# A change to a kernel

A Trainium2 kernel in Tile for eight cores. Each change is traced through the code before it is run; then its result is given, and at the end why.

## The inputs

From the reference program:

~~~python
kernel_name = 'mk_xattn_ffn_d2_seqx_r8_50ddb7'
~~~

The reference program's inputs, by name, type and shape, before any split over the cores:

~~~text
x: bfloat16 [16, 256, 128]
ctx_512: bfloat16 [16, 64, 64]
L0_xattn_Wk: bfloat16 [128, 128]
L0_xattn_bk: bfloat16 [128]
L0_xattn_Wq: bfloat16 [128, 128]
L0_xattn_bq: bfloat16 [128]
L0_xattn_Wv: bfloat16 [128, 128]
L0_xattn_bv: bfloat16 [128]
L0_xattn_Wck: bfloat16 [64, 128]
L0_xattn_bck: bfloat16 [128]
L0_xattn_Wcq: bfloat16 [128, 128]
L0_xattn_bcq: bfloat16 [128]
L0_xattn_Wcv: bfloat16 [64, 128]
L0_xattn_bcv: bfloat16 [128]
L0_xattn_Wp: bfloat16 [128, 128]
L0_xattn_bp: bfloat16 [128]
L0_ffn_Wr: bfloat16 [128, 8]
L0_ffn_br: bfloat16 [8]
L0_ffn_W1: bfloat16 [8, 128, 128]
L0_ffn_b1: bfloat16 [8, 128]
L0_ffn_W2: bfloat16 [8, 128, 128]
L0_ffn_b2: bfloat16 [8, 128]
L1_xattn_Wq: bfloat16 [128, 128]
L1_xattn_bq: bfloat16 [128]
L1_xattn_Wk: bfloat16 [64, 128]
L1_xattn_bk: bfloat16 [128]
L1_xattn_Wv: bfloat16 [64, 128]
L1_xattn_bv: bfloat16 [128]
L1_ffn_wr: bfloat16 [8, 128]
L1_ffn_w1: bfloat16 [8, 128, 512]
L1_ffn_b1: bfloat16 [8, 512]
L1_ffn_w2: bfloat16 [8, 512, 128]
L1_ffn_b2: bfloat16 [8, 128]
~~~

## The kernel

This version passes the check below.

~~~python
import concourse.bass as bass
import concourse.tile as tile
from concourse import mybir
BF = mybir.dt.bfloat16
F32 = mybir.dt.float32
I32 = mybir.dt.int32
U32 = mybir.dt.uint32
ACT = mybir.ActivationFunctionType
ALU = mybir.AluOpType
AX = mybir.AxisListType
ENG = mybir.EngineType
SHARD = ("core_a", "core_b", "hbm")
GROUPS = [list(range(8))]
CAP = 1280.0
SC = float(1.0 / 8.0 ** 0.5)
def input_shard_spec():
    return {"x": (SHARD, None, None), "ctx_512": (SHARD, None, None)}
def kernel(tc, ins, outs):
    nc = tc.nc
    x, ctx = ins["x"], ins["ctx_512"]
    out = outs[0]
    pid = nc.partition_id()
    with (
        tc.tile_pool(name="const", bufs=1) as cp,
        tc.tile_pool(name="work", bufs=2) as wp,
        tc.tile_pool(name="prob", bufs=5) as pp,
        tc.tile_pool(name="hid", bufs=8) as hp_,
        tc.tile_pool(name="big", bufs=2, space=bass.MemoryType.PSUM) as pbig,
        tc.tile_pool(name="acc", bufs=1, space=bass.MemoryType.PSUM) as pacc,
        tc.tile_pool(name="misc", bufs=2, space=bass.MemoryType.PSUM) as pm,
        tc.manual_schedule(engines={ENG.Activation, ENG.Pool, ENG.SP, ENG.PE, ENG.DVE}),
    ):
        x_sb = cp.tile([128, 2, 2, 128], BF, name="x_sb")
        xv = x[:, :, :].rearrange("b (p t) d -> p b t d", t=2)
        def load(name, shape, src, eng):
            t = cp.tile(shape, BF, name=name)
            eng.dma_start(out=t[:], in_=src)
            return t
        def col(key, eng):
            return load("c_" + key, [128, 1], ins[key][:].unsqueeze(1), eng)
        def w0(key, eng, k=128):
            return load("w_" + key, [k, 128], ins["L0_xattn_" + key][:, :], eng)
        SP, AC, GP = nc.sync, nc.scalar, nc.gpsimd
        LNEXP = "natural_log_exp_and_others"
        nc.scalar.preload_act_table_set(LNEXP)
        SP.dma_start(out=x_sb[:], in_=xv)
        w = {}
        w["Wk"] = w0("Wk", AC)
        w["Wq"] = w0("Wq", SP)
        iot = cp.tile([128, 1], I32, name="iot")
        GP.iota(iot[:], pattern=[[0, 1]], base=0, channel_multiplier=1)
        bk = col("L0_xattn_bk", GP)
        ident = cp.tile([128, 128], BF, name="ident")
        GP.memset(ident[:], 0.0)
        GP.affine_select(out=ident[:], in_=ident[:], pattern=[[-1, 128]], compare_op=ALU.not_equal, fill=1.0, base=0, channel_multiplier=1)
        bq = col("L0_xattn_bq", GP)
        w["Wv"] = w0("Wv", SP)
        bvb = load("bvb", [128, 128], ins["L0_xattn_bv"][:].unsqueeze(0).to_broadcast([128, 128]), SP)
        ctx_sb = load("ctx_sb", [128, 64], ctx[:, :, :].rearrange("b k c -> (b k) c"), SP)
        w["Wck"] = w0("Wck", SP, 64)
        w["Wcq"] = w0("Wcq", SP)
        w["Wcv"] = w0("Wcv", SP, 64)
        bck = col("L0_xattn_bck", GP)
        bcq = col("L0_xattn_bcq", GP)
        bcvb = load("bcvb", [128, 128], ins["L0_xattn_bcv"][:].unsqueeze(0).to_broadcast([128, 128]), SP)
        w["Wp"] = w0("Wp", SP)
        bpb = load("bpb", [128, 128], ins["L0_xattn_bp"][:].unsqueeze(0).to_broadcast([128, 128]), SP)
        w1k = load("w1k", [64, 128], ins["L1_xattn_Wk"][:, :], SP)
        w1v = load("w1v", [64, 128], ins["L1_xattn_Wv"][:, :], SP)
        w1q = load("w1q", [128, 128], ins["L1_xattn_Wq"][:, :], SP)
        fWr = load("fWr", [128, 8], ins["L0_ffn_Wr"][:, :], SP)
        br_row = load("br_row", [1, 8], ins["L0_ffn_br"][:].unsqueeze(0), SP)
        fW1 = load("fW1", [128, 8, 128], ins["L0_ffn_W1"][:, :, :].rearrange("e d f -> d e f"), SP)
        fW2 = load("fW2", [128, 8, 128], ins["L0_ffn_W2"][:, :, :].rearrange("e f d -> f e d"), SP)
        wz = cp.tile([128, 512], BF, name="wz")
        nc.vector.memset(wz[:], 0.0)
        eps = cp.tile([128, 1], F32, name="eps")
        nc.vector.memset(eps[:], 1e-5)
        one1 = cp.tile([1, 1], F32, name="one1")
        nc.vector.memset(one1[:], 1.0)
        jm = cp.tile([128, 4], BF, name="jm")
        iof = cp.tile([128, 1], F32, name="iof")
        nc.vector.tensor_scalar(out=iot[:], in0=iot[:], scalar1=31, scalar2=None, op0=ALU.bitwise_and)
        nc.vector.tensor_scalar(out=iot[:], in0=iot[:], scalar1=3, scalar2=None, op0=ALU.arith_shift_right)
        nc.vector.tensor_copy(out=iof[:], in_=iot[:])
        for j in range(4):
            nc.vector.tensor_scalar(out=jm[:, j : j + 1], in0=iof[:], scalar1=float(j), scalar2=None, op0=ALU.is_equal)
        VS = []
        for b in range(2):
            t_ = cp.tile([128, 2, 16, 9], BF, name="VS%d" % b)
            nc.vector.memset(t_[:, :, :, 8:9], 1.0)
            VS.append(t_)
        VC = cp.tile([128, 2, 4, 2, 2, 9], BF, name="VC")
        GP.memset(VC[:], 0.0)
        for u in range(2):
            GP.memset(VC[64 * u : 64 * u + 64, :, :, :, u, 8:9], 1.0)
        h4s = []
        for b in range(2):
            t_ = cp.tile([128, 2, 128], BF, name="h4_%d" % b)
            nc.vector.memset(t_[:, :, 0:1], 1.0)
            h4s.append(t_)
        ones = cp.tile([128, 256], BF, name="ones")
        nc.vector.memset(ones[:], 1.0)
        def warm_in(dst, n):
            for _ in range(n):
                nc.tensor.matmul(dst, lhsT=wz[:, 0:128], rhs=wz[:, 0 : dst.shape[-1]], start=False, stop=True, skip_group_check=True)
        def evac(b, dst, src):
            if b == 0:
                nc.scalar.copy(dst, src)
            else:
                nc.vector.tensor_copy(out=dst, in_=src)
        def stats(src):
            st = wp.tile([128, 2, 6], F32, name="st")
            mv = wp.tile([128, 2, 2], F32, name="mv")
            for t in range(2):
                nc.vector.bn_stats(out=st[:, t, :], in_=src[:, t, :])
            for t in range(2):
                nc.vector.bn_aggr(out=mv[:, t, :], in_=st[:, t, :])
            return mv
        def rstd_(mv):
            lnv = wp.tile([128, 2], F32, name="lnv")
            rs = wp.tile([128, 2], F32, name="rstd")
            nc.scalar.activation(lnv[:], mv[:, :, 1], ACT.Ln, bias=eps[:])
            nc.scalar.activation(rs[:], lnv[:], ACT.Exp, scale=-0.5)
            return rs
        def normal(h, src, mv, rs, lo=0):
            for t in range(2):
                nc.vector.tensor_scalar(out=h[:, t, lo:], in0=src[:, t, lo:], scalar1=mv[:, t, 0:1], scalar2=rs[:, t : t + 1], op0=ALU.subtract, op1=ALU.mult)
        def transposes(h):
            tp = pm.tile([128, 2, 128], BF, name="m")
            for t in range(2):
                nc.tensor.transpose(tp[:, t, :], h[:, t, :], ident[:])
            return tp
        ctxT = cp.tile([64, 128], BF, name="ctxT")
        ctxD = cp.tile([64, 2, 2, 64], BF, name="ctxD")
        kcTm = cp.tile([128, 4, 128], BF, name="kcTm")
        def ctx_1():
            tp = pm.tile([128, 1024], BF, name="m")
            nc.tensor.transpose(tp[0:64, 0:128], ctx_sb[:], ident[:])
            nc.vector.tensor_copy(out=ctxT[:], in_=tp[0:64, 0:128])
            nc.vector.tensor_copy(out=ctxD[:], in_=ctxT[:].rearrange("c (b k) -> c b k", b=2).unsqueeze(2).to_broadcast([64, 2, 2, 64]))
        def ctx_2():
            mp = pm.tile([128, 512], F32, name="m")
            nc.tensor.matmul(mp[:, 0:128], lhsT=w["Wck"][:], rhs=ctxT[:], start=True, stop=True)
            kc = wp.tile([128, 128], BF, name="kc")
            nc.vector.tensor_scalar(out=kc[:], in0=mp[:, 0:128], scalar1=bck[:], scalar2=None, op0=ALU.add)
            for j in range(4):
                nc.vector.tensor_scalar(out=kcTm[:, j, :], in0=kc[:], scalar1=jm[:, j : j + 1], scalar2=None, op0=ALU.mult)
        def ctx_3():
            mp = pm.tile([128, 512], F32, name="m")
            for b in range(2):
                nc.tensor.matmul(mp[:, b * 128 : b * 128 + 128], lhsT=ctxD[:, b, :, :].rearrange("c u k -> c (u k)"), rhs=w["Wcv"][:], start=True, stop=True)
            for b in range(2):
                for u in range(2):
                    rr = slice(64 * u, 64 * u + 64)
                    nc.vector.tensor_tensor(
                        out=VC[rr, b, :, :, u, 0:8],
                        in0=mp[rr, b * 128 : b * 128 + 128].rearrange("p (g u j d) -> p g u j d", g=4, u=2, j=2)[:, :, u],
                        in1=bcvb[rr].rearrange("p (g u j d) -> p g u j d", g=4, u=2, j=2)[:, :, u],
                        op=ALU.add,
                    )
        def front_ln(b):
            xb = x_sb[:, b]
            mv = stats(xb)
            rs = rstd_(mv)
            h = wp.tile([128, 2, 128], BF, name="ha_")
            normal(h, xb, mv, rs)
            return h
        def front_t(b, h):
            tp = transposes(h)
            hT = wp.tile([128, 256], BF, name="hTa")
            nc.vector.tensor_copy(out=hT[:].rearrange("d (p t) -> d t p", t=2), in_=tp[:])
            return hT
        def front_kq(b, hT):
            mk = pm.tile([128, 512], F32, name="m")
            nc.tensor.matmul(mk[:, 0:256], lhsT=w["Wk"][:], rhs=hT[:], start=True, stop=True)
            mq = pm.tile([128, 512], F32, name="m")
            nc.tensor.matmul(mq[:, 0:256], lhsT=w["Wq"][:], rhs=hT[:], start=True, stop=True)
            kTm = wp.tile([128, 4, 256], BF, name="kTm")
            qT = wp.tile([128, 256], BF, name="qT")
            kT = wp.tile([128, 256], BF, name="kT")
            nc.vector.tensor_scalar(out=kT[:], in0=mk[:, 0:256], scalar1=bk[:], scalar2=None, op0=ALU.add)
            if b == 0:
                nc.scalar.activation(qT[:], mq[:, 0:256], ACT.Identity, bias=bq[:])
            else:
                nc.vector.tensor_scalar(out=qT[:], in0=mq[:, 0:256], scalar1=bq[:], scalar2=None, op0=ALU.add)
            for j in range(4):
                nc.vector.tensor_scalar(out=kTm[:, j, :], in0=kT[:], scalar1=jm[:, j : j + 1], scalar2=None, op0=ALU.mult)
            return kTm, qT
        def front_v(b, hT):
            mv_ = pm.tile([128, 512], F32, name="m")
            for t in range(2):
                nc.tensor.matmul(mv_[:, t * 128 : t * 128 + 128], lhsT=hT[:, t * 128 : t * 128 + 128], rhs=w["Wv"][:], start=True, stop=True)
            nc.vector.tensor_tensor(
                out=VS[b][:, :, :, 0:8],
                in0=mv_[:, 0:256].rearrange("p (t h d) -> p t h d", t=2, h=16),
                in1=bvb[:].rearrange("p (h d) -> p h d", h=16).unsqueeze(1).to_broadcast([128, 2, 16, 8]),
                op=ALU.add,
            )
        def front_qc(b, hT):
            mq = pm.tile([128, 512], F32, name="m")
            nc.tensor.matmul(mq[:, 0:256], lhsT=w["Wcq"][:], rhs=hT[:], start=True, stop=True)
            qcT = wp.tile([128, 256], BF, name="qcT")
            nc.vector.tensor_scalar(out=qcT[:], in0=mq[:, 0:256], scalar1=bcq[:], scalar2=None, op0=ALU.add)
            return qcT
        def rg(g):
            return slice(32 * g, 32 * g + 32)
        def scores(b, kind, gp, kTm, qT, qcT):
            s = pbig.tile([128, 2, 512], F32, name="s")
            p = pp.tile([128, 2, 512], BF, name="p")
            if kind[0] == "A":
                for ji in range(2):
                    for gi in range(2):
                        r = rg(2 * gp + gi)
                        nc.tensor.matmul(s[:, gi, ji * 256 : ji * 256 + 256], lhsT=kTm[r, 2 * kind[1] + ji, 0:128], rhs=qT[r, :], start=True, stop=True)
            elif kind[0] == "B":
                for j in range(4):
                    for gi in range(2):
                        r = rg(2 * gp + gi)
                        nc.tensor.matmul(s[:, gi, j * 128 : j * 128 + 128], lhsT=kTm[r, j, 128:256], rhs=qT[r, 128:256], start=True, stop=True)
            else:
                for ji in range(2):
                    for hf in range(2):
                        for gi in range(2):
                            r = rg(2 * gp + gi)
                            nc.tensor.matmul(s[64 * hf : 64 * hf + 64, gi, ji * 256 : ji * 256 + 256], lhsT=kcTm[r, 2 * hf + ji, b * 64 : b * 64 + 64], rhs=qcT[r, :], start=True, stop=True)
            nc.scalar.activation(p[:], s[:], ACT.Exp, scale=SC)
            if kind[0] == "A":
                m = p[:].rearrange("p g (j q) -> p g j q", q=256)[:, :, :, 0:128]
                nc.gpsimd.affine_select(out=m, in_=m, pattern=[[0, 2], [0, 2], [1, 128]], compare_op=ALU.is_ge, fill=0.0, base=0, channel_multiplier=-1)
            elif kind[0] == "B":
                m = p[:].rearrange("p g (j q) -> p g j q", q=128)
                nc.gpsimd.affine_select(out=m, in_=m, pattern=[[0, 2], [0, 4], [1, 128]], compare_op=ALU.is_ge, fill=0.0, base=0, channel_multiplier=-1)
            return p
        def pv(acc, b, kind, gp, p):
            aS = acc["S"][:, 0:288].rearrange("p (t h c) -> p t h c", t=2, c=9) if kind[0] != "C" else None
            aC = acc["C"][:, 0:288].rearrange("p (t g j c) -> p t g j c", t=2, g=4, j=2) if kind[0] == "C" else None
            for gi in range(2):
                g = 2 * gp + gi
                if kind[0] == "A":
                    for ji in range(2):
                        h = 4 * g + 2 * kind[1] + ji
                        for t in range(2):
                            nc.tensor.matmul(aS[:, t, h, :], lhsT=p[:, gi, ji * 256 + t * 128 : ji * 256 + t * 128 + 128], rhs=VS[b][:, 0, h, :], start=(kind[1] == 0 and gp == 0 and gi == 0 and ji == 0 and t == 0), stop=True, skip_group_check=True)
                elif kind[0] == "B":
                    for j in range(4):
                        h = 4 * g + j
                        nc.tensor.matmul(aS[:, 1, h, :], lhsT=p[:, gi, j * 128 : j * 128 + 128], rhs=VS[b][:, 1, h, :], start=False, stop=True, skip_group_check=True)
                else:
                    for ji in range(2):
                        for t in range(2):
                            nc.tensor.matmul(aC[:, t, g, ji, :], lhsT=p[:, gi, ji * 256 + t * 128 : ji * 256 + t * 128 + 128], rhs=VC[:, b, g, ji].rearrange("p u c -> p (u c)"), start=(gp == 0 and gi == 0 and ji == 0 and t == 0), stop=True, skip_group_check=True)
        def new_acc(which):
            return pacc.tile([128, 512], F32, name="acc" + which)
        ORDER = [[("A", 0), ("A", 1), ("C", 0), ("B", 0)], [("C", 0), ("A", 0), ("A", 1), ("B", 0)]]
        x4 = cp.tile([128, 2, 256], BF, name="x4")
        accm = cp.tile([128, 2, 2, 128], F32, name="accm")
        hT4 = cp.tile([128, 512], BF, name="hT4")
        def router0(b):
            aC = accs[b]["C"]
            R0 = wp.tile([1, 16], F32, name="R0")
            nc.vector.reciprocal(out=R0[:], in_=aC[0:1, 0:144].rearrange("p (n c) -> p n c", c=9)[:, :, 8])
            yc0 = wp.tile([1, 128], F32, name="yc0")
            for u in range(2):
                nc.vector.tensor_tensor(
                    out=yc0[:].rearrange("p (g u j d) -> p g u j d", g=4, u=2, j=2)[:, :, u],
                    in0=aC[0:1, 0:144].rearrange("p (g j u c) -> p g u j c", g=4, j=2, c=9)[:, :, u, :, 0:8],
                    in1=R0[:].rearrange("p (g j u) -> p g u j", j=2, u=2)[:, :, u].unsqueeze(3).to_broadcast([1, 4, 2, 8]),
                    op=ALU.mult,
                )
            y0 = wp.tile([1, 128], BF, name="y0")
            nc.vector.tensor_tensor(out=y0[:].rearrange("p (h d) -> p h d", d=8), in0=yc0[:].rearrange("p (h d) -> p h d", d=8), in1=VS[b][0:1, 0, :, 0:8], op=ALU.add)
            yield
            mr = pm.tile([128, 512], F32, name="m")
            nc.tensor.matmul(mr[:, 0:1], lhsT=y0[:], rhs=ones[0:1, 0:1], start=True, stop=True)
            y0T = wp.tile([128, 1], BF, name="y0T")
            nc.vector.tensor_copy(out=y0T[:], in_=mr[:, 0:1])
            yield
            mr = pm.tile([128, 512], F32, name="m")
            nc.tensor.matmul(mr[0:1, 0:128], lhsT=y0T[:], rhs=w["Wp"][:], start=True, stop=True)
            x10 = wp.tile([1, 128], F32, name="x10")
            nc.vector.tensor_add(out=x10[:], in0=mr[0:1, 0:128], in1=xr[0:1, b, 0, :])
            st0 = wp.tile([1, 6], F32, name="st0")
            mv0 = wp.tile([1, 2], F32, name="mv0")
            nc.vector.bn_stats(out=st0[:], in_=x10[:])
            nc.vector.bn_aggr(out=mv0[:], in_=st0[:])
            ln0 = wp.tile([1, 1], F32, name="ln0")
            rs0 = wp.tile([1, 1], F32, name="rs0")
            nc.scalar.activation(ln0[:], mv0[:, 1:2], ACT.Ln, bias=eps[0:1, :])
            nc.scalar.activation(rs0[:], ln0[:], ACT.Exp, scale=-0.5)
            xm0 = wp.tile([1, 128], F32, name="xm0")
            nc.vector.tensor_scalar(out=xm0[:], in0=x10[:], scalar1=mv0[:, 0:1], scalar2=None, op0=ALU.subtract)
            yield
            mr = pm.tile([128, 512], F32, name="m")
            nc.tensor.matmul(mr[:, 0:1], lhsT=xm0[:], rhs=one1[:], start=True, stop=True)
            xm0T = wp.tile([128, 1], F32, name="xm0T")
            nc.vector.tensor_copy(out=xm0T[:], in_=mr[:, 0:1])
            yield
            mr = pm.tile([128, 512], F32, name="m")
            nc.tensor.matmul(mr[0:1, 0:8], lhsT=xm0T[:], rhs=fWrf[:], start=True, stop=True)
            sc = wp.tile([1, 8], F32, name="sc")
            nc.vector.scalar_tensor_tensor(out=sc[:], in0=mr[0:1, 0:8], scalar=rs0[:], in1=brf[:], op0=ALU.mult, op1=ALU.add)
            m8 = wp.tile([1, 8], F32, name="m8")
            i8 = wp.tile([1, 8], U32, name="i8")
            nc.vector.max_with_indices(out_max=m8[:], out_indices=i8[:], in_=sc[:])
            chosen[b] = i8
            yield
        chosen, evs = {}, {}
        def load_choice(b):
            evs[b] = [nc.tensor.value_load(chosen[b][0:1, k : k + 1], min_val=0, max_val=7) for k in range(2)]
        def chain(b, acc):
            aS, aC = acc["S"], acc["C"]
            R = wp.tile([128, 2, 32], F32, name="R")
            yS = wp.tile([128, 2, 128], BF, name="yS")
            yC = wp.tile([128, 2, 128], BF, name="yC")
            nc.vector.reciprocal(out=R[:, 1, :], in_=aC[:, 0:288].rearrange("p (n c) -> p n c", c=9)[:, :, 8])
            for u in range(2):
                nc.vector.tensor_tensor(
                    out=yC[:].rearrange("p t (g u j d) -> p (t g) u j d", g=4, u=2, j=2)[:, :, u],
                    in0=aC[:, 0:288].rearrange("p (n j u c) -> p n u j c", j=2, u=2, c=9)[:, :, u, :, 0:8],
                    in1=R[:, 1, :].rearrange("p (n j u) -> p n u j", j=2, u=2)[:, :, u].unsqueeze(3).to_broadcast([128, 8, 2, 8]),
                    op=ALU.mult,
                )
            yield
            nc.vector.reciprocal(out=R[:, 0, :], in_=aS[:, 0:288].rearrange("p (n c) -> p n c", c=9)[:, :, 8])
            nc.vector.tensor_tensor(out=yS[:].rearrange("p t (h d) -> p (t h) d", d=8), in0=aS[:, 0:288].rearrange("p (n c) -> p n c", c=9)[:, :, 0:8], in1=R[:, 0, :].unsqueeze(2).to_broadcast([128, 32, 8]), op=ALU.mult)
            y = wp.tile([128, 2, 128], BF, name="y")
            nc.vector.tensor_tensor(out=y[:], in0=yS[:], in1=yC[:], op=ALU.add)
            yield
            tp = transposes(y)
            yT = wp.tile([128, 256], BF, name="yT")
            nc.vector.tensor_copy(out=yT[:], in_=tp[:].rearrange("d t p -> d (t p)"))
            yield
            mp = pm.tile([128, 2, 128], F32, name="m")
            for t in range(2):
                nc.tensor.matmul(mp[:, t, :], lhsT=yT[:, t::2], rhs=w["Wp"][:], start=True, stop=True)
            x1 = wp.tile([128, 2, 128], F32, name="x1")
            nc.vector.tensor_add(out=x1[:], in0=mp[:], in1=xr[:, b])
            yield
            mv = stats(x1)
            rs = rstd_(mv)
            h = wp.tile([128, 2, 128], BF, name="hf")
            normal(h, x1, mv, rs)
            yield
            tp = transposes(h)
            hT = wp.tile([128, 256], BF, name="hTf")
            nc.vector.tensor_copy(out=hT[:], in_=tp[:].rearrange("d t p -> d (t p)"))
            yield
            ev = evs[b]
            hp = pm.tile([128, 2, 256], F32, name="m")
            ga = wp.tile([128, 2, 256], BF, name="ga")
            fW1f = fW1[:].rearrange("p e f -> p (e f)")
            fW2f = fW2[:].rearrange("p e f -> p (e f)")
            for k in range(2):
                nc.tensor.matmul(hp[:, k, :], lhsT=fW1f[:, bass.ds(ev[k] * 128, 128)], rhs=hT[:], start=True, stop=False)
                nc.tensor.matmul(hp[:, k, :], lhsT=fb1z[:, bass.ds(ev[k] * 128, 128)], rhs=ones[:], start=False, stop=True)
            yield "gelu"
            nc.scalar.activation(ga[:], hp[:], ACT.Gelu)
            mp = pm.tile([128, 2, 128], F32, name="m")
            for t in range(2):
                for k in range(2):
                    nc.tensor.matmul(mp[:, t, :], lhsT=ones[:, 0:128], rhs=fb2z[:, bass.ds(ev[k] * 128, 128)], start=(t == 0 and k == 0), stop=False, skip_group_check=True)
            for t in range(2):
                for k in range(2):
                    nc.tensor.matmul(mp[:, t, :], lhsT=ga[:, k, t * 128 : t * 128 + 128], rhs=fW2f[:, bass.ds(ev[k] * 128, 128)], start=False, stop=True, skip_group_check=True)
            x2 = wp.tile([128, 2, 128], F32, name="x2")
            nc.vector.scalar_tensor_tensor(out=x2[:], in0=mp[:], scalar=0.5, in1=x1[:], op0=ALU.mult, op1=ALU.add)
            mv = stats(x2)
            yield "postgelu"
            if b == 0:
                nc.scalar.preload_act_table_set(LNEXP)
            rs = rstd_(mv)
            h = wp.tile([128, 2, 128], BF, name="hc")
            normal(h, x2, mv, rs)
            yield
            tp = transposes(h)
            hT = wp.tile([128, 256], BF, name="hTc")
            evac(b, hT[:], tp[:].rearrange("d t p -> d (t p)"))
            yield
            sp = pm.tile([128, 2, 64], F32, name="m")
            for t in range(2):
                nc.tensor.matmul(sp[:, t, :], lhsT=ones[:, 0:128], rhs=crow[:, b * 64 : b * 64 + 64], start=True, stop=False)
                nc.tensor.matmul(sp[:, t, :], lhsT=hT[:, t * 128 : t * 128 + 128], rhs=M1[:, b * 64 : b * 64 + 64], start=False, stop=True)
            nm = wp.tile([128, 2], F32, name="nm")
            nc.vector.tensor_reduce(out=nm[:], in_=sp[:], axis=AX.X, op=ALU.max, negate=True)
            p = wp.tile([128, 2, 64], BF, name="p1")
            L = wp.tile([128, 2], F32, name="L1")
            for t in range(2):
                nc.scalar.activation(p[:, t, :], sp[:, t, :], ACT.Exp, bias=nm[:, t : t + 1], accum_out=L[:, t : t + 1])
            yield
            R1 = wp.tile([128, 2], F32, name="R1")
            nc.vector.reciprocal(out=R1[:], in_=L[:])
            tp = pm.tile([128, 1024], BF, name="m")
            for t in range(2):
                nc.tensor.transpose(tp[0:64, t * 128 : t * 128 + 128], p[:, t, :], ident[:])
            pT = wp.tile([64, 256], BF, name="pT")
            evac(b, pT[:], tp[0:64, 0:256])
            yield
            mp = pm.tile([128, 512], F32, name="m")
            for t in range(2):
                nc.tensor.matmul(mp[:, t * 128 : t * 128 + 128], lhsT=pT[:, t * 128 : t * 128 + 128], rhs=v1[:, b, :], start=True, stop=True)
            x3 = accm[:, b]
            for t in range(2):
                nc.vector.scalar_tensor_tensor(out=x3[:, t, :], in0=mp[:, t * 128 : t * 128 + 128], scalar=R1[:, t : t + 1], in1=x2[:, t, :], op0=ALU.mult, op1=ALU.add)
            mv = stats(x3)
            yield
            rs = rstd_(mv)
            normal(h4s[b], x3, mv, rs, lo=1)
            yield
            tp = transposes(h4s[b])
            nc.vector.tensor_copy(out=hT4[:, b * 256 : b * 256 + 256], in_=tp[:].rearrange("d t p -> d (t p)"))
            yield "end"
        xr = cp.tile([128, 2, 2, 128], F32, name="xr")
        fWrf = cp.tile([128, 8], F32, name="fWrf")
        brf = cp.tile([1, 8], F32, name="brf")
        fb1z = cp.tile([128, 1024], BF, name="fb1z")
        fb2z = cp.tile([128, 1024], BF, name="fb2z")
        k1T = cp.tile([128, 128], BF, name="k1T")
        v1 = cp.tile([64, 2, 128], BF, name="v1")
        w1qT = cp.tile([128, 128], BF, name="w1qT")
        M1 = cp.tile([128, 128], BF, name="M1")
        crow = cp.tile([128, 128], BF, name="crow")
        nc.vector.memset(crow[:], 0.0)
        mw1 = cp.tile([128, 8, 512], BF, name="mw1")
        mw1b = cp.tile([128, 8, 512], BF, name="mw1b")
        mw2 = cp.tile([128, 8, 4, 128], BF, name="mw2")
        wr2 = cp.tile([128, 16], BF, name="wr2")
        tri = cp.tile([128, 128], BF, name="tri")
        io8 = cp.tile([128, 8], F32, name="io8")
        rmask = cp.tile([128, 8, 8], F32, name="rmask")
        GP.memset(fb1z[:], 0.0)
        GP.memset(fb2z[:], 0.0)
        SP.dma_start(out=fb1z[0:1, :], in_=ins["L0_ffn_b1"][:, :].rearrange("e f -> (e f)").unsqueeze(0))
        SP.dma_start(out=fb2z[0:1, :], in_=ins["L0_ffn_b2"][:, :].rearrange("e f -> (e f)").unsqueeze(0))
        b1q = col("L1_xattn_bq", SP)
        b1k = col("L1_xattn_bk", SP)
        bv1b = load("bv1b", [64, 128], ins["L1_xattn_bv"][:].unsqueeze(0).to_broadcast([64, 128]), SP)
        mwr = load("mwr", [8, 128], ins["L1_ffn_wr"][:, :], SP)
        mwrb = load("mwrb", [128, 8], ins["L1_ffn_wr"][:, 0:1].rearrange("e o -> o e").to_broadcast([128, 8]), SP)
        b2sb = load("b2sb", [8, 128], ins["L1_ffn_b2"][:, :], SP)
        for q in range(2):
            es = slice(4 * q, 4 * q + 4)
            SP.dma_start(out=mw1[:, es, :], in_=ins["L1_ffn_w1"][es, :, :].rearrange("e d f -> d e f"))
            SP.dma_start(out=mw1b[:, es, :], in_=ins["L1_ffn_w1"][es, 0:1, :].rearrange("e o f -> o e f").to_broadcast([128, 4, 512]))
        for q in range(2):
            es = slice(4 * q, 4 * q + 4)
            SP.dma_start(out=mw2[:, es, :, :], in_=ins["L1_ffn_w2"][es, :, :].rearrange("e (c f) d -> f e c d", f=128))
        def late_x():
            for b in range(2):
                GP.tensor_tensor(out=xr[:, b], in0=x_sb[:, b], in1=bpb[:].unsqueeze(1).to_broadcast([128, 2, 128]), op=ALU.add)
            nc.vector.tensor_copy(out=fWrf[:], in_=fWr[:])
            nc.vector.tensor_copy(out=brf[:], in_=br_row[:])
        def late_l1a():
            mp = pm.tile([128, 512], F32, name="m")
            nc.tensor.matmul(mp[:, 0:128], lhsT=w1k[:], rhs=ctxT[:], start=True, stop=True)
            nc.vector.tensor_scalar(out=k1T[:], in0=mp[:, 0:128], scalar1=b1k[:], scalar2=None, op0=ALU.add)
            tp = pm.tile([128, 1024], BF, name="m")
            nc.tensor.transpose(tp[:, 0:128], w1q[:], ident[:])
            nc.vector.tensor_copy(out=w1qT[:], in_=tp[:, 0:128])
        def late_l1b():
            mp = pm.tile([128, 512], F32, name="m")
            for b in range(2):
                nc.tensor.matmul(mp[0:64, b * 128 : b * 128 + 128], lhsT=ctxT[:, b * 64 : b * 64 + 64], rhs=w1v[:], start=True, stop=True)
            nc.vector.tensor_tensor(out=v1[:], in0=mp[0:64, 0:256].rearrange("p (b d) -> p b d", b=2), in1=bv1b[:].unsqueeze(1).to_broadcast([64, 2, 128]), op=ALU.add)
        def late_l1c():
            mp = pm.tile([128, 512], F32, name="m")
            nc.tensor.matmul(mp[:, 0:128], lhsT=w1qT[:], rhs=k1T[:], start=True, stop=True)
            nc.tensor.matmul(mp[0:1, 128:256], lhsT=b1q[:], rhs=k1T[:], start=True, stop=True)
            nc.vector.tensor_copy(out=M1[:], in_=mp[:, 0:128])
            nc.vector.tensor_copy(out=crow[0:1, :], in_=mp[0:1, 128:256])
        def late_router():
            tp = pm.tile([128, 1024], BF, name="m")
            nc.tensor.transpose(tp[:, 0:8], mwr[:, :], ident[0:8, 0:8])
            wrd = wp.tile([128, 8], F32, name="wrd")
            nc.vector.tensor_tensor(out=wrd[:], in0=tp[:, 0:8], in1=mwrb[:], op=ALU.subtract)
            nc.vector.tensor_copy(out=wr2[:, 0:8], in_=wrd[:])
            nc.vector.tensor_tensor(out=wr2[:, 8:16], in0=wrd[:], in1=wr2[:, 0:8], op=ALU.subtract)
        def late_w1(e):
            GP.tensor_tensor(out=mw1[:, e, :], in0=mw1[:, e, :], in1=mw1b[:, e, :], op=ALU.subtract)
        def late_pool():
            GP.memset(tri[:], 1.0)
            GP.affine_select(out=tri[:], in_=tri[:], pattern=[[1, 128]], compare_op=ALU.is_gt, fill=0.0, base=0, channel_multiplier=-1)
            GP.iota(io8[:], pattern=[[1, 8]], base=0, channel_multiplier=0, allow_small_or_imprecise_dtypes=True)
            GP.memset(rmask[:], 1.0)
            GP.affine_select(out=rmask[:], in_=rmask[:], pattern=[[1, 8], [-1, 8]], compare_op=ALU.is_gt, fill=0.0, base=0, channel_multiplier=0)
        fr = [{}, {}]
        def do_t(b):
            fr[b]["hT"] = front_t(b, fr[b]["h"])
        def do_kq(b):
            fr[b]["kTm"], fr[b]["qT"] = front_kq(b, fr[b]["hT"])
        def do_qc(b):
            fr[b]["qcT"] = front_qc(b, fr[b]["hT"])
        wt = pbig.tile([128, 2, 512], F32, name="s")
        for i in range(10):
            nc.tensor.matmul(wt[:, i % 2, :], lhsT=wz[:, 0:128], rhs=wz[:], start=True, stop=True, skip_group_check=True)
        fr[0]["h"] = front_ln(0)
        do_t(0)
        for i in range(2):
            nc.tensor.matmul(wt[:, i % 2, :], lhsT=wz[:, 0:128], rhs=wz[:], start=True, stop=True, skip_group_check=True)
        do_kq(0)
        fr[1]["h"] = front_ln(1)
        accs, gens = [None, None], [None, None]
        r0 = [None, None]
        def start_chain(b):
            gens[b] = chain(b, accs[b])
            next(gens[b])
        def start_r0(b):
            r0[b] = router0(b)
            next(r0[b])
        def step(b):
            return lambda: next(gens[b])
        def rstep(b):
            return lambda: next(r0[b])
        work = {
            0: [lambda: front_v(0, fr[0]["hT"]), ctx_1],
            1: [lambda: do_qc(0), ctx_2],
            2: [ctx_3, late_x],
            3: [lambda: do_t(1)],
            4: [lambda: do_qc(1)],
            5: [lambda: do_kq(1)],
            6: [lambda: front_v(1, fr[1]["hT"])],
            8: [lambda: start_r0(0), lambda: start_chain(0)],
            9: [rstep(0)],
            10: [step(0), rstep(0)],
            11: [step(0), rstep(0)],
            12: [lambda: start_r0(1), step(0), rstep(0)],
            13: [rstep(1), step(0)],
            14: [rstep(1), lambda: start_chain(1), step(0)],
            15: [rstep(1)],
            16: [rstep(1)],
        }
        LP = 2
        chunks = [(b, kind, gp) for b in range(2) for kind in ORDER[b] for gp in range(2)]
        ps = []
        n_ch = len(chunks)
        accs = [{}, {}]
        for i in range(n_ch + 1 + LP):
            if i < n_ch:
                b, kind, gp = chunks[i]
                ps.append(scores(b, kind, gp, fr[b]["kTm"], fr[b]["qT"], fr[b].get("qcT")))
            k = i - 1
            if k < 0:
                continue
            for f in work.get(k, []):
                f()
            j = k - LP
            if 0 <= j < n_ch:
                b, kind, gp = chunks[j]
                which = "C" if kind[0] == "C" else "S"
                if which not in accs[b]:
                    accs[b][which] = new_acc(which)
                pv(accs[b], b, kind, gp, ps[j])
        late_l1a()
        late_l1b()
        load_choice(0)
        load_choice(1)
        late_pool()
        next(gens[1])
        for e in range(8):
            late_w1(e)
        SP.dma_start(out=mw1[0:1, :, :], in_=ins["L1_ffn_b1"][:, :].unsqueeze(0))
        wt2 = pbig.tile([128, 2, 512], F32, name="s")
        nc.tensor.matmul(wt2[:, 0, :], lhsT=wz[:, 0:128], rhs=wz[:], start=True, stop=True, skip_group_check=True)
        r = None
        while r != "gelu":
            r = next(gens[0])
        r = None
        while r != "gelu":
            r = next(gens[1])
        next(gens[0])
        next(gens[1])
        late_l1c()
        late_router()
        while True:
            a_ = next(gens[0])
            b_ = next(gens[1])
            if b_ == "end":
                break
        NE = 8
        units = [(b, e) for b in range(2) for e in range(NE)]
        has = {}
        def w1_unit(u):
            b, e = units[u]
            s = pbig.tile([128, 4, 256], F32, name="s")
            ha = hp_.tile([128, 4, 256], BF, name="ha")
            for c in range(4):
                nc.tensor.matmul(s[:, c, :], lhsT=mw1[:, e, c * 128 : c * 128 + 128], rhs=hT4[:, b * 256 : b * 256 + 256], start=True, stop=True)
            nc.scalar.activation(ha[:], s[:], ACT.Gelu_apprx_tanh)
            has[u] = ha
        def w2_unit(u):
            b, e = units[u]
            ha = has.pop(u)
            yp = (pacc.tile([128, 2, 128], F32, name="accS" if u % 4 == 0 else "accC") if u % 2 == 0 else pm.tile([128, 2, 128], F32, name="m"))
            for t in range(2):
                for c in range(4):
                    nc.tensor.matmul(yp[:, t, :], lhsT=ha[:, c, t * 128 : t * 128 + 128], rhs=mw2[:, e, c, :], start=(c == 0), stop=(c == 3))
            for t in range(2):
                o = x4[:, b, t * 128 : t * 128 + 128] if e == NE - 1 else accm[:, b, t, :]
                nc.vector.scalar_tensor_tensor(out=o, in0=yp[:, t, :], scalar=gt[:, 2 * b + t, e : e + 1], in1=accm[:, b, t, :], op0=ALU.mult, op1=ALU.add)
        w1_unit(0)
        lg = pm.tile([128, 4, 16], F32, name="m")
        for t in range(4):
            nc.tensor.matmul(lg[:, t, :], lhsT=hT4[:, t * 128 : t * 128 + 128], rhs=wr2[:], start=True, stop=True)
        w1_unit(1)
        lgs = cp.tile([128, 4, 8], F32, name="lgs")
        lgh = cp.tile([128, 4, 8], F32, name="lgh")
        nc.vector.tensor_copy(out=lgh[:], in_=lg[:, :, 0:8])
        nc.vector.tensor_tensor(out=lgs[:], in0=lg[:, :, 8:16], in1=lgh[:], op=ALU.add)
        m8 = cp.tile([128, 4, 8], F32, name="m8r")
        i8 = cp.tile([128, 4, 8], U32, name="i8r")
        for t in range(4):
            nc.vector.max_with_indices(out_max=m8[:, t, :], out_indices=i8[:, t, :], in_=lgs[:, t, :])
        i8f = cp.tile([128, 4, 2], F32, name="i8f")
        nc.vector.tensor_copy(out=i8f[:], in_=i8[:, :, 0:2])
        oh = [cp.tile([128, 4, 8], F32, name="oh%d" % k) for k in range(2)]
        for k in range(2):
            nc.vector.tensor_tensor(out=oh[k][:], in0=io8[:].unsqueeze(1).to_broadcast([128, 4, 8]), in1=i8f[:, :, k : k + 1].to_broadcast([128, 4, 8]), op=ALU.is_equal)
        mk = cp.tile([128, 2, 2, 8], F32, name="mk")
        nc.vector.tensor_add(out=mk[:].rearrange("p b t e -> p (b t) e"), in0=oh[0][:], in1=oh[1][:])
        ms = cp.tile([128, 2, 8], BF, name="ms")
        nc.vector.tensor_add(out=ms[:], in0=mk[:, :, 0, :], in1=mk[:, :, 1, :])
        w1_unit(2)
        cnt_p = pm.tile([128, 3, 8], F32, name="m")
        nc.tensor.matmul(cnt_p[:, 2, :], lhsT=ones[:, 0:128], rhs=ms[:, 0, :], start=True, stop=False)
        nc.tensor.matmul(cnt_p[:, 2, :], lhsT=ones[:, 0:128], rhs=ms[:, 1, :], start=False, stop=True)
        nc.tensor.matmul(cnt_p[:, 0, :], lhsT=tri[:], rhs=ms[:, 0, :], start=True, stop=True)
        nc.tensor.matmul(cnt_p[:, 1, :], lhsT=tri[:], rhs=ms[:, 1, :], start=True, stop=False)
        nc.tensor.matmul(cnt_p[:, 1, :], lhsT=ones[:, 0:128], rhs=ms[:, 0, :], start=False, stop=True)
        mine = cp.tile([128, 8], F32, name="mine")
        nc.vector.tensor_copy(out=mine[:], in_=cnt_p[:, 2, :])
        allc = cp.tile([128, 8, 8], F32, name="allc")
        with tc.collective(replica_groups=GROUPS, shared_outs=[allc[:]], sems=1) as cc:
            (rv,) = cc.sems
            inc = cc.remote_dma_broadcast_einops(allc[:], mine[:], remote_sem=rv, repeat="R p f -> S p R f")
            cc.wait_inc(rv, inc, acquire=[allc[:]])
        pos = cp.tile([128, 2, 2, 8], F32, name="pos")
        nc.vector.tensor_copy(out=pos[:, :, 0, :], in_=cnt_p[:, 0:2, :])
        nc.vector.tensor_add(out=pos[:, :, 1, :], in0=pos[:, :, 0, :], in1=mk[:, :, 0, :])
        dd = cp.tile([128, 4], F32, name="dd")
        nc.vector.tensor_sub(out=dd[:], in0=m8[:, :, 0], in1=m8[:, :, 1])
        th = cp.tile([128, 4], F32, name="th")
        nc.scalar.activation(th[:], dd[:], ACT.Tanh, scale=0.5)
        g0_ = cp.tile([128, 4], F32, name="g0")
        g1_ = cp.tile([128, 4], F32, name="g1")
        nc.vector.tensor_scalar(out=g0_[:], in0=th[:], scalar1=0.5, scalar2=0.5, op0=ALU.mult, op1=ALU.add)
        nc.vector.tensor_scalar(out=g1_[:], in0=th[:], scalar1=-0.5, scalar2=0.5, op0=ALU.mult, op1=ALU.add)
        gt = cp.tile([128, 4, 8], F32, name="gt")
        gt1 = cp.tile([128, 4, 8], F32, name="gt1")
        nc.vector.tensor_tensor(out=gt[:], in0=oh[0][:], in1=g0_[:].unsqueeze(2).to_broadcast([128, 4, 8]), op=ALU.mult)
        nc.vector.tensor_tensor(out=gt1[:], in0=oh[1][:], in1=g1_[:].unsqueeze(2).to_broadcast([128, 4, 8]), op=ALU.mult)
        nc.vector.tensor_add(out=gt[:], in0=gt[:], in1=gt1[:])
        am = cp.tile([128, 8, 8], F32, name="am")
        nc.vector.tensor_tensor(out=am[:], in0=allc[:], in1=rmask[:].rearrange("p r q -> p (r q)")[:, bass.ds(pid * 8, 8)].unsqueeze(2).to_broadcast([128, 8, 8]), op=ALU.mult)
        base = cp.tile([128, 8], F32, name="base")
        nc.vector.tensor_reduce(out=base[:], in_=am[:].rearrange("p r e -> p e r"), axis=AX.X, op=ALU.add)
        posf = pos[:].rearrange("p b t e -> p (b t) e")
        nc.vector.tensor_tensor(out=posf, in0=posf, in1=base[:].unsqueeze(1).to_broadcast([128, 4, 8]), op=ALU.add)
        nc.vector.scalar_tensor_tensor(out=gt[:], in0=posf, scalar=CAP, in1=gt[:], op0=ALU.is_lt, op1=ALU.mult)
        gtb = cp.tile([128, 4, 8], BF, name="gtb")
        nc.vector.tensor_copy(out=gtb[:], in_=gt[:])
        ov = out[:, :, :].rearrange("(r b) (p t) d -> p b r (t d)", r=8, t=2)
        def gather(b):
            every = cp.tile([128, 8, 256], BF, name="every%d" % b)
            with tc.collective(replica_groups=GROUPS, shared_outs=[every[:]], sems=1) as cc:
                (rv,) = cc.sems
                inc = cc.remote_dma_broadcast_einops(every[:], x4[:, b, :], remote_sem=rv, repeat="R p f -> S p R f")
                cc.wait_inc(rv, inc, acquire=[every[:]])
            for q in range(2):
                SP.dma_start(out=ov[:, b, 4 * q : 4 * q + 4], in_=every[:, 4 * q : 4 * q + 4, :])
        def b2_bias():
            tp = pm.tile([128, 1024], BF, name="m")
            for t in range(4):
                nc.tensor.transpose(tp[0:8, t * 128 : t * 128 + 128], gtb[:, t, :], ident[:])
            gT = cp.tile([8, 512], BF, name="gT")
            nc.vector.tensor_copy(out=gT[:], in_=tp[0:8, 0:512])
            mp = pm.tile([128, 4, 128], F32, name="m")
            for t in range(4):
                nc.tensor.matmul(mp[:, t, :], lhsT=gT[:, t * 128 : t * 128 + 128], rhs=b2sb[:], start=True, stop=True)
            am_ = accm[:].rearrange("p b t d -> p (b t d)")
            nc.vector.tensor_tensor(out=am_, in0=mp[:].rearrange("p t d -> p (t d)"), in1=am_, op=ALU.add)
        LAG = 3
        n = len(units)
        for u in range(LAG, n + LAG):
            if u < n:
                w1_unit(u)
            w2_unit(u - LAG)
            if u - LAG == 5:
                b2_bias()
            if u - LAG == NE - 1:
                gather(0)
        gather(1)
~~~

## The check

Each version is built for the chip and then run in the instruction-level simulator with its race detector on. The run must end, and the outputs must be finite and agree with the reference within bounds. A version can fail by a data race, a semaphore race, a deadlock, NaN or inf, wrong values, a read of memory that it has not written, or a refusal by the build. The simulator fills memory that was never written with NaN and refuses most reads of bytes that still belong to an earlier tile. Tile gives a tile its slot at its first write; tiles of one tag take their slots in the order in which the code first writes them, while other ready work may be reordered; a deadlock over slots is found when the kernel is built.

## Change 1, to the kernel above

~~~diff
--- before.py
+++ after.py
@@ -339,6 +339,8 @@
             yield
             mv = stats(x1)
             rs = rstd_(mv)
+            if b == 1:
+                yield
             h = wp.tile([128, 2, 128], BF, name="hf")
             normal(h, x1, mv, rs)
             yield
@@ -347,24 +349,25 @@
             nc.vector.tensor_copy(out=hT[:], in_=tp[:].rearrange("d t p -> d (t p)"))
             yield
             ev = evs[b]
-            hp = pm.tile([128, 2, 256], F32, name="m")
+            fs = pbig.tile([128, 2, 512], F32, name="s")
+            hp = fs[:, 0, :].rearrange("p (k q) -> p k q", k=2)
             ga = wp.tile([128, 2, 256], BF, name="ga")
             fW1f = fW1[:].rearrange("p e f -> p (e f)")
             fW2f = fW2[:].rearrange("p e f -> p (e f)")
             for k in range(2):
                 nc.tensor.matmul(hp[:, k, :], lhsT=fW1f[:, bass.ds(ev[k] * 128, 128)], rhs=hT[:], start=True, stop=False)
                 nc.tensor.matmul(hp[:, k, :], lhsT=fb1z[:, bass.ds(ev[k] * 128, 128)], rhs=ones[:], start=False, stop=True)
-            yield "gelu"
-            nc.scalar.activation(ga[:], hp[:], ACT.Gelu)
-            mp = pm.tile([128, 2, 128], F32, name="m")
+            mp = fs[:, 1, 0:256].rearrange("p (t d) -> p t d", t=2)
             for t in range(2):
                 for k in range(2):
                     nc.tensor.matmul(mp[:, t, :], lhsT=ones[:, 0:128], rhs=fb2z[:, bass.ds(ev[k] * 128, 128)], start=(t == 0 and k == 0), stop=False, skip_group_check=True)
+            yield "gelu"
+            nc.scalar.activation(ga[:], hp, ACT.Gelu)
             for t in range(2):
                 for k in range(2):
                     nc.tensor.matmul(mp[:, t, :], lhsT=ga[:, k, t * 128 : t * 128 + 128], rhs=fW2f[:, bass.ds(ev[k] * 128, 128)], start=False, stop=True, skip_group_check=True)
             x2 = wp.tile([128, 2, 128], F32, name="x2")
-            nc.vector.scalar_tensor_tensor(out=x2[:], in0=mp[:], scalar=0.5, in1=x1[:], op0=ALU.mult, op1=ALU.add)
+            nc.vector.scalar_tensor_tensor(out=x2[:], in0=mp, scalar=0.5, in1=x1[:], op0=ALU.mult, op1=ALU.add)
             mv = stats(x2)
             yield "postgelu"
             if b == 0:
@@ -526,8 +529,6 @@
             12: [lambda: start_r0(1), step(0), rstep(0)],
             13: [rstep(1), step(0)],
             14: [rstep(1), lambda: start_chain(1), step(0)],
-            15: [rstep(1)],
-            16: [rstep(1)],
         }
         LP = 2
         chunks = [(b, kind, gp) for b in range(2) for kind in ORDER[b] for gp in range(2)]
@@ -550,32 +551,34 @@
                 if which not in accs[b]:
                     accs[b][which] = new_acc(which)
                 pv(accs[b], b, kind, gp, ps[j])
-        late_l1a()
-        late_l1b()
+        next(gens[1])
         load_choice(0)
-        load_choice(1)
+        next(r0[1])
+        next(gens[1])
+        next(r0[1])
         late_pool()
-        next(gens[1])
         for e in range(8):
             late_w1(e)
         SP.dma_start(out=mw1[0:1, :, :], in_=ins["L1_ffn_b1"][:, :].unsqueeze(0))
-        wt2 = pbig.tile([128, 2, 512], F32, name="s")
-        nc.tensor.matmul(wt2[:, 0, :], lhsT=wz[:, 0:128], rhs=wz[:], start=True, stop=True, skip_group_check=True)
-        r = None
-        while r != "gelu":
-            r = next(gens[0])
-        r = None
-        while r != "gelu":
-            r = next(gens[1])
+        late_l1a()
+        next(gens[1])
+        next(gens[1])
         next(gens[0])
-        next(gens[1])
+        load_choice(1)
+        late_l1b()
         late_l1c()
         late_router()
+        next(gens[1])
+        next(gens[1])
+        assert next(gens[1]) == "gelu"
+        for lead in range(2):
+            next(gens[0])
         while True:
-            a_ = next(gens[0])
-            b_ = next(gens[1])
-            if b_ == "end":
+            next(gens[1])
+            if next(gens[0]) == "end":
                 break
+        for lead in range(2):
+            next(gens[1])
         NE = 8
         units = [(b, e) for b in range(2) for e in range(NE)]
         has = {}
~~~

### Trace

1. The diff, in order.
 - `chain`, after `rs = rstd_(mv)`: an extra `yield` when `b == 1`. Tiles `mv`, `rstd`, `x1` (pool `wp`, two buffers) stay live across it.
 - `chain`, FFN: `hp` and `mp` leave tag `m` and become views of one `fs` tile, tag `s` of `pbig`, `[128, 2, 512]` F32, two banks.
 - The four `fb2z` bias matmuls move in front of `yield "gelu"`. The operands `hp` and `mp` are passed without `[:]`.
 - `work`: entries 15 and 16, both `rstep(1)`, go.
 - Tail: the order of `gens`, `r0`, `load_choice`, `late_*` is rewritten; `wt2` and its warm-up matmul go.
 - The final loop steps `gens[1]` first and tests `gens[0]` for `"end"`, with two lead steps before and two after.

2. Count the yields of `chain`. Y1 yC, Y2 y, Y3 yT, Y4 x1, (Y4b, b=1 only), Y5 hf, Y6 hTf, Y7 "gelu", Y8 "postgelu", Y9 hc, Y10 hTc, Y11 p, Y12 pT, Y13 x3, Y14 h4, Y15 "end". There are 16 chunks and LP = 2, so `k` runs 0 to 17. `gens[0]` starts at k=8 (Y1) and steps at 10, 11, 12, 13, 14, reaching Y6. `gens[1]` starts at k=14 and stands at Y1 when the loop ends.

3. Count `router0`: Z1 y0, Z2 y0T, Z3 xm0, Z4 xm0T, Z5 chosen. For b=1: start at 12, steps at 13 and 14, giving Z3. The two `next(r0[1])` in the tail give Z4 and Z5, and Z5 executes `chosen[b] = i8`. `load_choice(1)` stands later, so `chosen[1]` exists. `chosen[0]` was set at k=12, before `load_choice(0)`.

4. Run the tail. `next(gens[1])` Y2, `load_choice(0)`, Z4, Y3, Z5, `late_pool`, `late_w1`, the bias-row DMA, `late_l1a`, then Y4 and Y4b, then `next(gens[0])` Y7 of chain 0, `load_choice(1)`, `late_l1b`, `late_l1c`, `late_router`, then Y5, Y6, and `assert next(gens[1]) == "gelu"` at Y7. Six steps precede the assert and Y1+6 is Y6, so the assert holds. Lead: `gens[0]` to Y8, Y9. Loop trip 1: `gens[1]` Y8, `gens[0]` Y10. Trip 3: Y10 and Y12. Trip 6: Y13 and Y15, "end", break. Two more steps take `gens[1]` to Y14 and Y15, writing `hT4[:, 256:512]`. Neither generator runs out, and all of `hT4` and `accm` is written before `w1_unit(0)` and `lg`.

5. Does a moved read come ahead of its writer?
 - Y2 of chain 1 reads `aS`; the last `pv` is j=15 at k=17, inside the loop.
 - Chain 0's Y7 uses `evs[0]`, loaded. Chain 1's Y7 uses `evs[1]`, loaded by `load_choice(1)` just earlier.
 - `M1` and `crow` are first read at Y11, in loop trip 2; `late_l1c` is before. `late_l1c` reads `k1T`, `w1qT` from `late_l1a`, earlier.
 - `v1` is read at Y13; `late_l1b` is earlier. `wr2` comes from `late_router`, before `lg`.
 - `tri`, `io8`, `rmask` are read only after the chains.
 Every such read has its write earlier in the code, under the same name.

6. PSUM space. `pbig` is 2 × 2 banks, `pacc` two tags × 1, `pm` 2: 8 banks, as before. `fs` has the exact shape of the `s` tiles in `scores`.

7. Could the two `fs` tiles starve tag `s` under the manual order? First writes: score chunks 14 and 15, fs0 (Y7 of chain 0), fs1 (Y7 of chain 1), `w1_unit(0)`, `w1_unit(1)`. fs0 needs chunk 14's Exp finished, fs1 chunk 15's; both Exp instructions come earlier and need only earlier matmuls. `w1_unit(0)` waits for fs0, last read by chain 0's `x2` at Y8; `w1_unit(1)` for fs1, last read at chain 1's Y8. Both come before in code order, so no cycle forms. `wt2` has no other reader.

8. Are the accumulation bits right in `fs`? Bank 0: `hp[:, 0]` start, add; then `hp[:, 1]` start clears the bank's bits, but `hp[:, 0]` is complete and data is not cleared. Bank 1: the Trainium skill's PSUM page states that `first_mm` clears the 2 KiB bank and that a later matmul without it overwrites where the bit is clear. t=0,k=0 starts; t=0,k=1 adds; t=1,k=0 meets clear bits and overwrites; t=1,k=1 adds. After the yield the four `ga` matmuls add. The long gap matters only if another `first_mm` hits this bank. In between come fs1's matmuls (the other slot) and `m` tiles (other banks), and fs0 still owns its bank. The bits survive. The same holds for fs1, whose gap holds chain 0's `ga` matmuls in fs0.

9. Bank collisions: ACT reads `hp` in bank 0 while PE may touch `mp` in bank 1, which are different banks of one tile. The `x2` read by DVE follows the last `ga` matmul through a tracked same-bank dependence. `fs[:, 1, 256:512]` is never written, yet the views stop at column 256, so no reader meets it.

10. Operand legality: `fs[:, 0, :].rearrange("p (k q) -> p k q", k=2)` is 128×2×256, matching `ga`. `mp` is 128×2×128, matching `x1`; `scalar_tensor_tensor` has one PSUM input. Each matmul output is within a bank.

11. Slots in `wp`. Between Y4b and Y5 of chain 1 no `stats` or `rstd_` runs: `gens[0]` goes only Y6 to Y7, and the `late_*` calls take `wrd` alone. Chain 0's Y8 `mv` is consumed at Y9, before chain 1's Y8. In trip 4 chain 0 takes `mv` at Y13 and uses it in trip 5; chain 1 takes its own in trip 6. `x1`, `x2`, `hTf`, `p1`, `i8` have one tile per batch, two in all.

12. Tag `m`, two buffers: each remaining tile is evacuated before its generator yields, so interleaving leaves none pending. The former `hp` held over the yield is no longer there.

13. ACT tables: chain 0's Y9 preloads `LNEXP` and then chain 1 runs `Gelu` at Y8, and later `Ln` with no preload. Could a function run under the wrong set? The Trainium skill on ScalarE says a compiler pass puts a load before every activation that needs one, and the code already calls `Gelu` and `Tanh` with no preload line. The cost is extra loads, not wrong values.

14. PE order: `value_load` for batch 1 waits for DVE's `i8`, which depends only on PE matmuls issued earlier (Z4, Z5), so PE does not wait on itself. The `mw1` row-0 DMA still follows all eight `late_w1`.

15. Weighing: no fault was found. The riskiest new access is the open accumulation in `fs[:, 1, 0:256]` across the yield; it closes on `start=(t == 0 and k == 0)` with a tile that owns its bank until the `x2` read. The yield counts close on the assert at Y7 and "end" on trip 6. The forecast is a pass.

Verdict before the run: it passes the check (chance of passing: 92 in 100).

### Result

The version passed the check.

## Why change 1 passed

A near version deadlocked:

~~~text
concourse.bass_interp.DeadlockException: Deadlock detected!
Tile m_893 (needed by I-894, InstMatmult from kernel.py::362) is waiting for a slot of tag 'm' (without tag= or offset=, a tile's tag is its name) of pool 'misc' (bufs=2); all of that tag's slots are held by m_841, m_887.
If the tiles on a line above must be live at the same time, raise bufs= for their tag or give some of them another tag.
Core 0, ins I-895, InstMatmult from kernel.py::362 deadlocked waiting for instruction I-894, InstMatmult from kernel.py::362 to start in instruction I-895
[cut]
~~~

From that version to this one:

~~~diff
--- before.py
+++ after.py
@@ -350,5 +350,6 @@
             yield
             ev = evs[b]
-            hp = pm.tile([128, 2, 256], F32, name="m")
+            fs = pbig.tile([128, 2, 512], F32, name="s")
+            hp = fs[:, 0, :].rearrange("p (k q) -> p k q", k=2)
             ga = wp.tile([128, 2, 256], BF, name="ga")
             fW1f = fW1[:].rearrange("p e f -> p (e f)")
@@ -357,15 +358,15 @@
                 nc.tensor.matmul(hp[:, k, :], lhsT=fW1f[:, bass.ds(ev[k] * 128, 128)], rhs=hT[:], start=True, stop=False)
                 nc.tensor.matmul(hp[:, k, :], lhsT=fb1z[:, bass.ds(ev[k] * 128, 128)], rhs=ones[:], start=False, stop=True)
-            mp = pm.tile([128, 2, 128], F32, name="m")
+            mp = fs[:, 1, 0:256].rearrange("p (t d) -> p t d", t=2)
             for t in range(2):
                 for k in range(2):
                     nc.tensor.matmul(mp[:, t, :], lhsT=ones[:, 0:128], rhs=fb2z[:, bass.ds(ev[k] * 128, 128)], start=(t == 0 and k == 0), stop=False, skip_group_check=True)
             yield "gelu"
-            nc.scalar.activation(ga[:], hp[:], ACT.Gelu)
+            nc.scalar.activation(ga[:], hp, ACT.Gelu)
             for t in range(2):
                 for k in range(2):
                     nc.tensor.matmul(mp[:, t, :], lhsT=ga[:, k, t * 128 : t * 128 + 128], rhs=fW2f[:, bass.ds(ev[k] * 128, 128)], start=False, stop=True, skip_group_check=True)
             x2 = wp.tile([128, 2, 128], F32, name="x2")
-            nc.vector.scalar_tensor_tensor(out=x2[:], in0=mp[:], scalar=0.5, in1=x1[:], op0=ALU.mult, op1=ALU.add)
+            nc.vector.scalar_tensor_tensor(out=x2[:], in0=mp, scalar=0.5, in1=x1[:], op0=ALU.mult, op1=ALU.add)
             mv = stats(x2)
             yield "postgelu"
~~~

The easiest place to break was a PSUM tile left open over `yield "gelu"`. The change issues the `fb2z` matmuls before that yield, so each chain keeps an accumulator open until its `ga` matmuls, and both chains reach "gelu" before either continues.

The near version took `hp` and `mp` from tag `m`, `bufs=2`. The message has m_893 waiting with m_841 and m_887 holding both slots. Line 362, which I-894 comes from, is the `fb2z` matmul, so m_893 is an `mp`. The `m` tiles that the code writes outside the FFN are each read before their generator yields or their function ends, so m_893 is chain 1's `mp`, m_887 its `hp` and m_841 chain 0's `mp`. Chain 0's Gelu can free its own `hp`, but its `mp` waits for `ga` matmuls that stand behind I-894 on TensorE. Chain 1's `hp` waits for its Gelu, which the code places on ScalarE after chain 0's `rstd_`, itself behind those matmuls. That closes the cycle.

`fs = pbig.tile([128, 2, 512], F32, name="s")` prevents it: one tile per chain holds both views, two chains use the two `s` slots, and the next `s` tile, in `w1_unit(0)`, is written after both chains have read theirs. Tag `m` then holds nothing over a yield. The rule, a tag's slots being fewer than its tiles live at once in issue order while the releases of the tiles that hold them stand behind the waiting write, comes from the message and the code.

The trace in hindsight. The forecast was right. Step 7 decided it, with step 12: the `s` tag's first writes listed in order, fs0 and fs1 released before `w1_unit(0)` and `w1_unit(1)`, and no `m` tile left pending. Step 15 ranked the accumulation across the yield as the riskiest access; the near run shows the slot held by that same open tile, which step 7 had covered.



The pass settles the doubts of step 8 on the written bits, in the simulator, and of step 11 on the `wp` slots, when the kernel is built. Step 13's table reloads on the chip remain not run.

To carry over. When matmuls are moved ahead of a yield so that a PSUM accumulator stays open while another interleaved chain issues, count the tiles of its tag live at once and check that each release does not stand behind the waiting write, directly or through work on other in-order engines.
